# A change to a kernel

A Trainium2 kernel in raw Bass. Each change is traced through the code before it is run; then its result is given, and at the end why.

## The inputs

From the reference program:

~~~python
kernel_name = 'mk_gnn_resnorm_d2_gnn_r8_09f1d0'
~~~

The reference program's inputs, by name, type and shape:

~~~text
x: float32 [12500, 128]
src: int32 [200000]
dst: int32 [200000]
edge_type_8: int32 [200000]
L0_gnn_node_proj_w: float32 [128, 128]
L0_gnn_node_proj_b: float32 [128]
L0_gnn_edge_W: float32 [2, 8, 128, 128]
L0_gnn_edge_b: float32 [2, 8, 128]
L0_gnn_gru_wih: float32 [2, 384, 128]
L0_gnn_gru_whh: float32 [2, 384, 128]
L0_gnn_gru_bih: float32 [2, 384]
L0_gnn_gru_bhh: float32 [2, 384]
L0_gnn_out_w: float32 [128, 128]
L0_gnn_out_b: float32 [128]
L1_gnn_W1: float32 [128, 128]
L1_gnn_R1: float32 [128, 128]
L1_gnn_W2: float32 [128, 128]
L1_gnn_R2: float32 [128, 128]
L1_gnn_W3: float32 [128, 128]
L1_gnn_Wh: float32 [128, 128]
L1_gnn_bh: float32 [128]
~~~

## The kernel

This version passes the check below. Parts that the changes do not touch are left out, as marked.

~~~python
from contextlib import ExitStack
import concourse.bass as bass
from concourse import mybir
from concourse.alu_op_type import AluOpType as ALU
F32 = mybir.dt.float32
I32 = mybir.dt.int32
BF16 = mybir.dt.bfloat16
ACT = mybir.ActivationFunctionType
AX_X = mybir.AxisListType.X
P = 128
GROUP = 4
WINDOW_LOG2 = 7
WINDOW = 1 << WINDOW_LOG2
SLOTS = 24
TURN_GROUPS = SLOTS // GROUP
CHUNK = 512
TILES = CHUNK // P
WIDE = TILES
EPS = 1e-5
def gnn_kernel(nc, x, src, dst, edge_type, proj_w, proj_b, edge_w, gru_wih, gru_whh, gru_bih,
               gru_bhh, out_w, out_b, w1, r1, w2, r2, w3, wh, bh, out):
    nodes, feat = x.shape
    edges = src.shape[0]
    layers, types = edge_w.shape[0], edge_w.shape[1]
    gates = 3
    types_log2 = types.bit_length() - 1
    assert feat == P and types == 1 << types_log2 and types * P == 2 * CHUNK
    full_chunks = nodes // CHUNK
    tail_nodes = nodes - full_chunks * CHUNK
# ... lines 30 to 35 left out
    groups = edge_tiles // GROUP
    blocks = -(-edge_tiles // P)
# ... lines 38 to 40 left out
    last_groups = max(1, -(-(used_tiles - (turns - 1) * SLOTS) // GROUP))
    left_out = TURN_GROUPS - last_groups
    sums_width = nodes + WINDOW
    assert groups <= 512
    type_tables = [nc.dram_tensor(f"type_table{u}", (nodes, types * feat), F32, kind="Internal").ap() for u in range(2)]
    conv_tables = [nc.dram_tensor(f"conv_table{u}", (nodes, feat), F32, kind="Internal").ap() for u in range(2)]
    gathered = [t.rearrange("n (t d) -> (n t) d", t=types) for t in type_tables]
# ... lines 48 to 50 left out
    with ExitStack() as ctx:
        def sb(name, shape, dt=F32):
            return ctx.enter_context(nc.sbuf_tensor(name, shape, dt))
        def sem(name):
            return ctx.enter_context(nc.semaphore(name))
        sums = sb("sums", [P, 2, sums_width])
        idx = sb("idx", [P, edge_tiles], I32)
        offset = sb("offset", [P, edge_tiles])
        group_rows = sb("group_rows", [P, groups], I32)
        base_row = group_rows[0:1, :]
        window_row = group_rows[32:33, :]
        turn_ends = group_rows[64:65, 0:chunks + 1]
        plan_cell = sb("plan_cell", [1, 4], I32)
# ... lines 64 to 69 stand in the diff
        window_iota = sb("window_iota", [P, WINDOW])
        proj_wt = sb("proj_wt", [P, P])
        edge_wt = sb("edge_wt", [P, layers, types * P])
        gru_wt = sb("gru_wt", [P, layers, 2, gates * P])
        out_wt = sb("out_wt", [P, P])
        conv_w = sb("conv_w", [P, 6, P])
        proj_bias = sb("proj_bias", [P, 1])
        gate_bias = sb("gate_bias", [P, layers, 2, gates])
        rz_bias = sb("rz_bias", [P, layers, 2])
        bias_rows = sb("bias_rows", [1, 2, P])
        idx_ring = sb("idx_ring", [P, 2, SLOTS], I32)
        stat = sb("stat", [P, TILES, 6])
        moments = sb("moments", [P, TILES, 2])
        rstd = sb("rstd", [P, TILES])
        rows = sb("rows", [P, SLOTS, feat])
        onehot = sb("onehot", [P, 2, GROUP, WINDOW])
        onehot_bf16 = onehot[:, :, :, :].rearrange("p u t w -> p (u t w)").bitcast(BF16).rearrange(
            "p (u t w h) -> p u t w h", u=2, t=GROUP, h=2)[:, :, :, :, 1]
        nodes_region = sb("nodes_region", [P, (2 + 2 + 4) * CHUNK + WIDE * types * P])
        node_in = nodes_region[:, 0:2 * CHUNK].rearrange("p (u j d) -> p u j d", u=2, d=P)
        left = nodes_region[:, 2 * CHUNK:4 * CHUNK].rearrange("p (u n) -> p u n", u=2)
        tmp = nodes_region[:, 4 * CHUNK:8 * CHUNK].rearrange("p (u n) -> p u n", u=4)
        wide = nodes_region[:, 8 * CHUNK:8 * CHUNK + WIDE * types * P].rearrange("p (u n) -> p u n", u=WIDE)
        state_in = sb("state_in", [P, 2, CHUNK])
        state_out = sb("state_out", [P, 2, CHUNK])
        n_raw = layers * (types + 2 * gates) + 2
        raw_w = nodes_region[:, 0:n_raw * P].rearrange("p (k d) -> p k d", d=P)
        stage_words = blocks * P
# ... lines 98 to 101 left out
        extremes = sums_flat[:, 6 * stage_words:6 * stage_words + 2 * blocks].rearrange("p (k b) -> p k b", k=2)
        at_row = 6 * stage_words + 2 * blocks
# ... lines 104 to 109 left out
        group_row = row_part(2 * groups).rearrange("p (k n) -> p k n", k=2)
        turn_row = row_part(turns)
        before_row = row_part(chunks * turns).rearrange("p (c i) -> p c i", c=chunks)
        chunk_end_row = row_part(chunks)
        end_row = row_part(chunks + 1)
        check_row = row_part(chunks + turns)
        plan_row = row_part(8)
        bank = ctx.enter_context(nc.psum_tensor("bank", [P, 8, 512], F32))
        staged_zero = sem("staged_zero")
        edges_in = sem("edges_in")
        weights_in = sem("weights_in")
        raw_in = sem("raw_in")
        raw_turned = sem("raw_turned")
        raw_used = sem("raw_used")
        ident_zero = sem("ident_zero")
        const_ready = sem("const_ready")
        as_float = sem("as_float")
        turned = sem("turned")
        turn_out = sem("turn_out")
        ext_made = sem("ext_made")
# ... lines 130 to 135 stand in the diff
        group_done = sem("group_done")
        idx_ready = sem("idx_ready")
        onehot_ready = sem("onehot_ready")
        sums_added = sem("sums_added")
        windows_set = sem("windows_set")
        gate_passed = sem("gate_passed")
        row_landed = [sem(f"row_landed_{k}") for k in range(SLOTS)]
        phases_passed = {}
        def barrier(eng, name):
            n = phases_passed.get(name, 0) + 1
            phases_passed[name] = n
            eng.drain().then_inc(phase_done, 1)
            eng.wait_ge(phase_done, 5 * n)
        def gate(eng, *waits):
            for semaphore, count in waits:
                eng.wait_ge(semaphore, count)
                eng.sem_inc(gate_passed, 1)
        def width(c):
            return tail_nodes if isinstance(c, int) and c == full_chunks else CHUNK
# ... lines 155 to 157 left out
        def cols(c, n=None):
            return bass.ds(c * CHUNK, width(c) if n is None else n)
        def sweep(eng, stages):
            most = max(lag for _, lag in stages)
# ... lines 162 to 174 left out
        def reuse(eng, semaphore, c, depth=1, per=1, more=0):
            if not isinstance(c, int) or c >= depth:
                eng.wait_ge(semaphore, (c - depth) * per + (per if not more else more))
        def move_rows(eng, c, table, buf, load, semaphore):
            if width(c) == CHUNK:
                d = table[bass.ds(c * CHUNK, CHUNK), :].rearrange("(j p) d -> p j d", p=P)
                eng.dma_start(buf if load else d, d if load else buf).then_inc(semaphore, 16)
                return
            for j, at, n in tiles_of(c):
                d = table[c * CHUNK + at:c * CHUNK + at + n, :]
                buf_j = buf[0:n, j, :]
                eng.dma_start(buf_j if load else d, d if load else buf_j).then_inc(semaphore, 16)
        def moves(c, q):
            if isinstance(c, int):
# ... lines 189 to 200 stand in the diff
        last = blocks - 1
        last_full = full_rows - last * P
        assert 0 <= last_full < P and blocks * P >= edge_tiles
        def setup_sync(sp):
            sp.wait_ge(staged_zero, 3)
            for k, a in enumerate((dst, src, edge_type)):
                body = a[0:last * P * P].rearrange("(b p e) -> p b e", p=P, e=P)
                sp.dma_start(stage_int[:, k, 0:last, :], body).then_inc(edges_in, 16)
                if last_full:
                    sp.dma_start(stage_int[0:last_full, k, last, :],
                                 a[last * P * P:full_rows * P].rearrange("(p e) -> p e", e=P)).then_inc(edges_in, 16)
# ... lines 212 to 231 stand in the diff
            pool.iota(chunk_end_row, [[CHUNK, chunks]], base=CHUNK, channel_multiplier=0,
                      allow_small_or_imprecise_dtypes=True)
            pool.iota(window_iota0[:, :], [[1, WINDOW]], base=0, channel_multiplier=0,
                      allow_small_or_imprecise_dtypes=True).then_inc(const_ready, 1)
            pool.memset(zero[:, :], 0.0)
            pool.memset(eps[:, :], EPS)
            pool.memset(ones_bf16[:, :], 1.0)
            pool.memset(ones[:, :], 1.0).then_inc(const_ready, 1)
# ... lines 240 to 245 left out
        def block_tiles(b):
            return min(P, edge_tiles - b * P)
        def setup_vector(dve):
            dve.wait_ge(edges_in, 16 * n_edge_loads)
            for k in range(3):
                dve.tensor_copy(stage_f[:, k], stage_int[:, k]).then_inc(as_float, 1)
            dve.wait_ge(as_float, 3)
            dve.scalar_tensor_tensor(out=stage_type_f, in0=stage_src_f, scalar=float(types), in1=stage_type_f,
# ... lines 254 to 261 stand in the diff
                dve.tensor_copy(turn_to[k][:, b * P:b * P + block_tiles(b)],
                                bank[:, 4 + n % 4, 0:block_tiles(b)]).then_inc(turn_out, 1)
            for n in range(2 * blocks):
                b, k = n // 2, n % 2
                dve.wait_ge(ext_turned, n + 1)
                dve.tensor_copy(ext_row[:, k, b * P:(b + 1) * P], bank[0:1, 4 + n % 4, 0:P]).then_inc(ext_out, 1)
            dve.wait_ge(ext_out, 2 * blocks)
            for k, op in enumerate((ALU.min, ALU.max)):
                dve.tensor_reduce(group_row[:, k, :],
                                  ext_row[:, k, 0:edge_tiles].rearrange("p (g t) -> p g t", t=GROUP),
# ... lines 272 to 277 stand in the diff
                              AX_X, ALU.min).then_inc(group_step, 1)
            dve.wait_ge(group_step, 5)
            dve.tensor_reduce(plan_row[:, 0:1], group_row[:, 1, :], AX_X, ALU.max).then_inc(group_step, 1)
            dve.wait_ge(group_step, 6)
            dve.tensor_copy(plan_cell[0:1, 2:3], plan_row[:, 0:1]).then_inc(group_step, 1)
            dve.wait_ge(group_step, 7)
            dve.tensor_single_scalar(plan_cell[0:1, 3:4], plan_cell[0:1, 2:3], WINDOW_LOG2,
                                     ALU.logical_shift_right).then_inc(group_step, 1)
            dve.wait_ge(group_step, 8)
            dve.tensor_scalar(plan_cell[0:1, 0:1], plan_cell[0:1, 3:4], 1.0, None, ALU.add).then_inc(group_step, 1)
            shape = [1, chunks, turns]
            dve.tensor_tensor(before_row, turn_row.rearrange("p (c i) -> p c i", c=1).broadcast_to(shape),
                              chunk_end_row.rearrange("p (c i) -> p c i", i=1).broadcast_to(shape),
                              ALU.is_lt).then_inc(group_step, 1)
            dve.memset(end_row[:, 0:1], 0.0)
            dve.wait_ge(group_step, 10)
            dve.tensor_reduce(end_row[:, 1:chunks + 1], before_row, AX_X, ALU.add).then_inc(group_step, 1)
            dve.wait_ge(group_step, 11)
            dve.memset(end_row[:, chunks:chunks + 1], float(turns)).then_inc(group_step, 1)
            dve.wait_ge(group_step, 12)
            dve.tensor_copy(turn_ends, end_row).then_inc(group_step, 1)
            dve.tensor_tensor(check_row[:, 0:chunks], end_row[:, 1:chunks + 1], end_row[:, 0:chunks],
                              ALU.subtract).then_inc(group_step, 1)
            dve.tensor_tensor(check_row[:, chunks:chunks + turns - 1], turn_row[:, 1:turns],
                              turn_row[:, 0:turns - 1], ALU.subtract).then_inc(group_step, 1)
            dve.tensor_scalar(check_row[:, chunks + turns - 1:chunks + turns], plan_row[:, 0:1], -1.0,
                              float(WINDOW - 1), ALU.mult, ALU.add).then_inc(group_step, 1)
            dve.wait_ge(group_step, 16)
            dve.tensor_scalar(check_row[:, 0:chunks], check_row[:, 0:chunks], -1.0, None,
                              ALU.add).then_inc(group_step, 1)
            dve.wait_ge(group_step, 17)
# ... lines 309 to 323 stand in the diff
            pe.wait_ge(raw_used, n_raw)
            for n in range(2 * blocks):
                b, k = n // 2, n % 2
                if n >= 4:
                    pe.wait_ge(turn_out, n - 3)
                pe.transpose(bank[:, 4 + n % 4, 0:P], turn_from[k][:, b, :], ident[:, :]).then_inc(turned, 1)
            pe.wait_ge(ext_made, 2)
            pe.wait_ge(turn_out, 2 * blocks)
            for n in range(2 * blocks):
                b, k = n // 2, n % 2
# ... lines 334 to 342 stand in the diff
            return [(g, 1) for g in range(TURN_GROUPS)]
        def turn_tensor(pe, done, i, degrees):
            turn = pe.snap(pe.to_reg(done * turns + i))
            fewer = pe.snap(pe.to_reg(done * (turns - 1) + i)) if left_out else turn
            for g, count in turn_groups(i):
                pe.wait_ge(onehot_ready, turn * TURN_GROUPS + g + 1)
                pe.wait_ge(sums_added, turn * TURN_GROUPS + g + 1)
                if degrees:
                    for t in range(GROUP):
                        pe.matmul(bank[:, g % 2, WINDOW:2 * WINDOW], ones_bf16[:, :], onehot_bf16[:, g % 2, t, :],
                                  start=(t == 0), stop=(t == GROUP - 1))
                for t in range(GROUP):
                    k = g * GROUP + t
                    pe.wait_ge(row_landed[k], ((turn if g < last_groups else fewer) + 1) * 16)
                    mm = pe.matmul(bank[:, g % 2, 0:WINDOW], rows[:, k, :], onehot[:, g % 2, t, :],
                                   start=(t == 0), stop=(t == GROUP - 1))
                mm.then_inc(group_done, count)
        def turn_vector(dve, done, i, degrees):
            turn = dve.snap(dve.to_reg(done * turns + i))
# ... lines 362 to 364 left out
            def make(g, count):
                dve.wait_ge(group_done, turn * TURN_GROUPS + g + TURN_GROUPS - 1)
                tiles = offset[:, bass.ds((i * TURN_GROUPS + g) * GROUP, GROUP)]
                dve.tensor_tensor(
                    onehot[:, g % 2, :, :],
                    tiles.rearrange("p (t a) -> p t a", a=1).broadcast_to([P, GROUP, WINDOW]),
                    window_iota[:, :].rearrange("p (a w) -> p a w", a=1).broadcast_to([P, GROUP, WINDOW]),
# ... lines 372 to 374 left out
            def add(g, count):
                dve.wait_ge(group_done, turn * TURN_GROUPS + g + TURN_GROUPS + 1)
                dve.wait_ge(sums_added, turn * TURN_GROUPS + g + 2)
                to = sums[:, 0:planes, bass.ds(starts[g], WINDOW)]
                dve.tensor_tensor(to, to, bank[:, g % 2, 0:planes * WINDOW].rearrange(
                    "p (a w) -> p a w", a=planes), ALU.add).then_inc(sums_added, count)
            for g, count in in_turn:
                make(g, count)
                if g >= 1:
                    add(*in_turn[g - 1])
            add(*in_turn[-1])
# ... lines 386 to 388 left out
        def edge_pool(pool, number, rounds):
            def hand(i, u):
                pool.tensor_copy(idx_ring[:, u, :], idx[:, bass.ds(i * SLOTS, SLOTS)]).then_inc(idx_ready, 1)
            def take_turn(r, i, u):
                turn = pool.snap((rounds * number + r) * turns + i)
                for g, _ in turn_groups(i):
                    gate(pool, (group_done, turn * TURN_GROUPS + g + 1))
                    if g == 0:
                        gate(pool, (idx_ready, turn + 1))
                    if g == TURN_GROUPS - 1 and not (isinstance(i, int) and i == turns - 1):
                        hand(i + 1, 1 - u)
                    for k in range(g * GROUP, (g + 1) * GROUP):
# ... lines 401 to 403 left out
            with pool.Fori(0, rounds) as r:
                gate(pool, (group_done, pool.snap((rounds * number + r) * turns) * TURN_GROUPS + 1))
# ... lines 406 to 411 left out
        def edge_rounds(engine, eng, number, rounds):
# ... lines 413 to 420 left out
            elif engine == "vector":
                first_windows(eng)
                with eng.Fori(0, rounds) as r:
                    gate(eng, (windows_set, rounds * number + r + number + 1))
# ... lines 425 to 429 left out
                    eng.tensor_scalar(window_iota[:, :], window_iota[:, :], float(WINDOW), None, ALU.add)
                    eng.tensor_scalar(window_row, window_row, float(WINDOW), float(nodes), ALU.add,
# ... lines 432 to 449 left out
        def phase_sems(tag, names):
            return {name: sem(f"{tag}_{name}") for name in names}
        def type_bank(j, half, pairs):
            return (6 if pairs == 1 or j % 2 else 4) + half
        def type_rows_tensor(pe, ph, layer, pairs):
            def stage(c, q):
                pe.wait_ge(ph["left_ready"], c + 1)
                for j, at, n in tiles_of(c):
                    for h, copied in enumerate((ph["type_out_0"], ph["type_out_1"])):
                        if j >= pairs or not isinstance(c, int) or c >= 1:
                            pe.wait_ge(copied, c * TILES + (j - pairs + 1))
# ... lines 461 to 476 stand in the diff
                for j, at, n in tiles_of(c):
                    gate(sp, (ph["type_out_0"], c * TILES + j + 1), (ph["type_out_1"], c * TILES + j + 1))
                    sp.dma_start(table[bass.ds(c * CHUNK + at, n), :],
                                 wide[0:n, j, :]).then_inc(ph["type_stored"][j], 16)
            return stage
        def type_rows_end(sp, ph):
            for j in range(WIDE):
                sp.wait_ge(ph["type_stored"][j], 16 * (full_chunks + (j < tail_tiles)))
        project = phase_sems("project", ["x_turned", "xt_ready", "projected", "left_ready", "type_made",
                                         "type_out_0", "type_out_1"])
        def pair_sems(ph, tag, names, parts=2):
            for name in names:
                ph[name] = [sem(f"{tag}_{name}{u}") for u in range(parts)]
            return ph
        pair_sems(project, "project", ["x_in", "state_stored"])
        pair_sems(project, "project", ["type_stored"], WIDE)
# ... lines 493 to 497 left out
        def store_state(sp, ph, ready, buf):
            def stage(c, q):
                gate(sp, (ph[ready], c + 1))
                sp.dma_start(state_dram[:, cols(c)], buf[:, q, 0:width(c)]).then_inc(ph["state_stored"][q], 16)
            return stage
        def load_state(sp, ph, used):
            def stage(c, q):
                if not isinstance(c, int) or c >= 2:
                    gate(sp, (ph[used], c - 1))
                sp.dma_start(state_in[:, q, 0:width(c)], state_dram[:, cols(c)]).then_inc(ph["state_loaded"][q], 16)
            return stage
        def state_stores_end(sp, ph):
            for u in range(2):
                sp.wait_ge(ph["state_stored"][u], 16 * len(range(u, chunks, 2)))
        def left_free(eng, ph, c, q):
            if not isinstance(c, int) or c >= 2:
                eng.wait_ge(ph["type_made"], (c - 1) * (TILES * 2))
            buffer_stored(eng, ph["state_stored"], c, q)
        def nothing():
            pass
        def project_phase(engine, eng):
            ph = project
            if engine == "sync":
                def load(c, q):
                    if not isinstance(c, int) or c >= 2:
                        gate(eng, (ph["x_turned"], c - 1))
                    move_rows(eng, c, x, node_in[:, q], True, ph["x_in"][q])
                def end():
                    type_rows_end(eng, ph)
                    state_stores_end(eng, ph)
                return [(load, 0), (store_state(eng, ph, "left_ready", left), 2),
                        (type_rows_store(eng, ph, type_tables[0]), 3)], end
            if engine == "tensor":
                def turn(c, q):
                    wait_chunk(eng, ph, c, q)
                    reuse(eng, ph["xt_ready"], c)
                    for j, at, n in tiles_of(c):
                        mm = eng.transpose(bank[:, 2, at:at + n], node_in[0:n, q, j, :], ident[0:n, 0:n])
                    mm.then_inc(ph["x_turned"], 1)
                def proj(c, q):
                    n = width(c)
                    eng.wait_ge(ph["xt_ready"], c + 1)
# ... lines 540 to 562 stand in the diff
        def gru_tensor(pe, ph, layer):
            def stage(c, q):
                n = width(c)
                reuse(pe, ph["gates_free"], c)
                pe.wait_ge(ph["state_loaded"][q], (c - q) * 8 + 16)
                into = ((2, ((0, 0), (1, 0))), (3, ((0, 1), (1, 1))), (4, ((0, 2),)), (5, ((1, 2),)))
                for b, terms in into:
                    for k, (side, g) in enumerate(terms):
                        moving = state_in[:, q, 0:n] if side else sums[:, 0, cols(c)]
                        mm = pe.matmul(bank[:, b, 0:n], gru_wt[:, layer, side, g * P:(g + 1) * P], moving,
# ... lines 573 to 575 left out
        def gru_scalar_gates(act, ph, layer):
            def stage(c, q):
# ... lines 578 to 580 left out
                for g in range(2):
                    act.activation(tmp[:, g, 0:n], bank[:, 2 + g, 0:n], ACT.Sigmoid,
                                   bias=rz_bias[:, layer, g:g + 1]).then_inc(ph["rz_ready"], 1)
            return stage
        def gru_vector_candidate(dve, ph, layer):
            def stage(c, q):
# ... lines 587 to 589 left out
                dve.scalar_tensor_tensor(out=tmp[:, 2, 0:n], in0=bank[:, 5, 0:n],
                                         scalar=gate_bias[:, layer, 1, 2:3], in1=tmp[:, 0, 0:n],
                                         op0=ALU.add, op1=ALU.mult).then_inc(ph["cand_step"], 1)
                dve.wait_ge(ph["rz_ready"], c * 2 + 2)
                dve.wait_ge(ph["cand_step"], c + 1)
                dve.tensor_tensor(tmp[:, 2, 0:n], tmp[:, 2, 0:n], bank[:, 4, 0:n], ALU.add).then_inc(ph["gates_free"], 1)
            return stage
        def gru_scalar_tanh(act, ph, layer):
            def stage(c, q):
                n = width(c)
                act.wait_ge(ph["gates_free"], c + 1)
                act.activation(tmp[:, 3, 0:n], tmp[:, 2, 0:n], ACT.Tanh,
                               bias=gate_bias[:, layer, 0, 2:3]).then_inc(ph["cand_ready"], 1)
            return stage
        def gru_vector_blend(dve, ph, wait_left):
            def stage(c, q):
# ... lines 606 to 608 left out
                dve.tensor_tensor(tmp[:, 2, 0:n], state_in[:, q, 0:n], tmp[:, 3, 0:n],
                                  ALU.subtract).then_inc(ph["blend_step"], 1)
                dve.wait_ge(ph["blend_step"], c * 3 + 1)
                dve.tensor_tensor(tmp[:, 2, 0:n], tmp[:, 2, 0:n], tmp[:, 1, 0:n], ALU.mult).then_inc(ph["blend_step"], 1)
                dve.wait_ge(ph["blend_step"], c * 3 + 2)
                dve.tensor_tensor(tmp[:, 2, 0:n], tmp[:, 2, 0:n], tmp[:, 3, 0:n], ALU.add).then_inc(ph["blend_step"], 1)
                dve.wait_ge(ph["blend_step"], c * 3 + 3)
                dve.tensor_scalar(left[:, q, 0:n], tmp[:, 2, 0:n], 0.0, None, ALU.max).then_inc(ph["blended"], 1)
# ... lines 617 to 622 left out
        update1 = gru_phase("update1", ["type_made", "type_out_0", "type_out_1"])
        pair_sems(update1, "update1", ["type_stored"], WIDE)
        def update1_phase(engine, eng):
            ph = update1
            if engine == "sync":
                def end():
                    type_rows_end(eng, ph)
                    state_stores_end(eng, ph)
                return [(load_state(eng, ph, "blended"), 0), (store_state(eng, ph, "blended", left), 1),
                        (type_rows_store(eng, ph, type_tables[1]), 1)], end
            if engine == "tensor":
# ... lines 634 to 640 stand in the diff
                    eng.tensor_copy(sums[:, 0, cols(c)], zero[:, 0:1].broadcast_to([P, n]))
                def end():
                    eng.memset(sums[:, 0, nodes:sums_width], 0.0)
                return [(gru_vector_candidate(eng, ph, 0), 0),
                        (gru_vector_blend(eng, ph, lambda c, q: left_free(eng, ph, c, q)), 0), (clear, 0)], end
            return [], nothing
        def conv_rows_tensor(pe, ph, w, buf, wait_banks=None):
            def stage(c, q):
# ... lines 649 to 653 left out
                for j, at, m in tiles_of(c):
                    mm = pe.matmul(bank[0:m, 6, j * P:(j + 1) * P], buf(q)[:, at:at + m], conv_w[:, w, :],
# ... lines 656 to 658 left out
                pe.matmul(bank[:, 7, 0:n], conv_w[:, w, :], buf(q)[:, 0:n], start=True,
                          stop=True).then_inc(ph["loops_made"], 1)
            return stage
        def conv_rows_scalar(act, ph):
            def stage(c, q):
# ... lines 664 to 667 left out
                for m, j0, j1 in [(P, 0, TILES)] if n == CHUNK else [(m, j, j + 1) for j, _, m in tiles_of(c)]:
                    op = act.copy(wide[0:m, q, j0 * P:j1 * P], bank[0:m, 6, j0 * P:j1 * P])
                op.then_inc(ph["table_out"], 1)
                act.wait_ge(ph["loops_made"], c + 1)
                act.copy(sums[:, 0, cols(c)], bank[:, 7, 0:n]).then_inc(ph["loops_out"], 1)
            return stage
        def conv_rows_store(sp, ph, table):
            def stage(c, q):
                gate(sp, (ph["table_out"], c + 1))
                move_rows(sp, c, table, wide[:, q, 0:CHUNK].rearrange("p (j d) -> p j d", d=P), False,
                          ph["table_stored"][q])
            return stage
        def stores_end(sp, sems):
            for u in range(2):
                sp.wait_ge(sems[u], 16 * moves(chunks - 1, u))
        def norm_vector(dve, ph, b):
            def stage(c, q):
# ... lines 685 to 687 left out
                spans = [(P, 0, TILES)] if width(c) == CHUNK else [(m, j, j + 1) for j, _, m in tiles]
                for m, j0, j1 in spans:
                    r = node_in[0:m, q, j0:j1, :]
                    op = dve.tensor_tensor(r, r, bank[0:m, b, j0 * P:j1 * P].rearrange("p (j d) -> p j d", d=P), ALU.add)
                op.then_inc(ph["norm_step"], 1)
                dve.wait_ge(ph["norm_step"], c * 3 + 1)
                for j, _, m in tiles:
                    op = dve.bn_stats(stat[0:m, j, :], node_in[0:m, q, j, :])
                op.then_inc(ph["norm_step"], 1)
                gate(dve, (ph["norm_step"], c * 3 + 2))
                for j, _, m in tiles:
# ... lines 699 to 705 left out
                for j, _, m in tiles:
# ... lines 707 to 710 left out
        def norm_scalar(act, ph):
            def stage(c, q):
                act.wait_ge(ph["norm_step"], c * 3 + 3)
                for m, j0, j1 in [(P, 0, TILES)] if width(c) == CHUNK else [(m, j, j + 1) for j, _, m in tiles_of(c)]:
# ... lines 715 to 717 left out
        def normed_store(sp, ph, table):
            def stage(c, q):
                gate(sp, (ph["normed"], c + 1))
                move_rows(sp, c, table, node_in[:, q], False, ph["normed_stored"][q])
            return stage
        def load_again(sp, ph, table):
            def stage(c, q):
                if not isinstance(c, int) or c >= 2:
                    turned_too = [(ph["normed_turned"], c - 1)] if ph is update2 else []
                    gate(sp, (ph["normed_stored"][q], (c - q) * 8), *turned_too)
                move_rows(sp, c, table, node_in[:, q], True, ph["x_in"][q])
            return stage
        def out_rows_tensor(pe, ph, b, w, bias, lag_sem, wait_bank=None):
            def stage(c, q):
# ... lines 732 to 736 left out
                for j, at, m in tiles_of(c):
                    pe.matmul(bank[0:m, b, j * P:(j + 1) * P], left[:, q, at:at + m], w, start=True, stop=False)
                    mm = pe.matmul(bank[0:m, b, j * P:(j + 1) * P], ones[0:1, 0:m], bias, start=False, stop=True)
# ... lines 740 to 745 left out
        def scaled_buf(q):
            return wide[:, q, CHUNK:2 * CHUNK]
        def update2_phase(engine, eng):
            ph = update2
            if engine == "sync":
                def end():
                    stores_end(eng, ph["normed_stored"])
                    stores_end(eng, ph["table_stored"])
                    state_stores_end(eng, ph)
                return [(load_state(eng, ph, "blended"), 0), (load_again(eng, ph, x), 0),
                        (normed_store(eng, ph, x1_dram), 1), (store_state(eng, ph, "kept", state_out), 2),
                        (conv_rows_store(eng, ph, conv_tables[0]), 3)], end
            if engine == "tensor":
# ... lines 759 to 761 left out
                def turn(c, q):
# ... lines 763 to 765 left out
                    for j, at, m in tiles_of(c):
                        mm = eng.transpose(bank[:, 7, at:at + m], node_in[0:m, q, j, :], ident[0:m, 0:m])
# ... lines 768 to 772 left out
                return [(conv_rows_tensor(eng, ph, 0, scaled_buf, conv_banks), 3),
                        (out_rows_tensor(eng, ph, 6, out_wt[:, :], bias_rows[0:1, 0, :], ph["blended"], rows_bank), 1),
                        (gru_tensor(eng, ph, 1), 0), (turn, 2)], nothing
            if engine == "scalar":
# ... lines 777 to 779 left out
                def keep(c, q):
# ... lines 781 to 783 left out
                    eng.copy(state_out[:, q, 0:n], bank[:, 7, 0:n]).then_inc(ph["kept"], 1)
                return [(conv_rows_scalar(eng, ph), 3), (dinv, 0), (norm_scalar(eng, ph), 1),
                        (gru_scalar_gates(eng, ph, 1), 0), (gru_scalar_tanh(eng, ph, 1), 0), (keep, 2)], nothing
            if engine == "vector":
                def invert(c, q):
                    eng.reciprocal(sums[:, 1, cols(c)], sums[:, 1, cols(c)]).then_inc(ph["inverted"], 1)
                def scale(c, q):
# ... lines 791 to 794 left out
                    eng.tensor_tensor(scaled_buf(q)[:, 0:n], bank[:, 7, 0:n], sums[:, 1, cols(c)],
                                      ALU.mult).then_inc(ph["scaled"], 1)
                def end():
                    eng.tensor_single_scalar(idx[:, :], idx[:, :], types_log2, ALU.logical_shift_right)
                blend = gru_vector_blend(eng, ph, lambda c, q: reuse(eng, ph["rows_made"], c, 2))
                return [(invert, 0), (norm_vector(eng, ph, 6), 1), (gru_vector_candidate(eng, ph, 1), 0), (blend, 0),
                        (scale, 2)], end
            return [], nothing
# ... lines 803 to 807 left out
        def conv_phase(engine, eng, k):
            ph, root, nxt = convs[k], 2 * k + 1, 2 * k + 2
            keeps = k == 0
            if engine == "sync":
                def end():
                    stores_end(eng, ph["table_stored"])
                    if keeps:
                        state_stores_end(eng, ph)
                keep = [(store_state(eng, ph, "kept", state_out), 1)] if keeps else []
                return [(load_state(eng, ph, "root_made"), 0)] + keep + [(conv_rows_store(eng, ph, conv_tables[(k + 1) % 2]), 1)], end
            if engine == "tensor":
                def root_term(c, q):
# ... lines 820 to 822 left out
                    eng.matmul(bank[:, 2 + q, 0:n], conv_w[:, root, :], state_in[:, q, 0:n], start=True,
                               stop=True).then_inc(ph["root_made"], 1)
                return [(root_term, 0), (conv_rows_tensor(eng, ph, nxt, lambda q: left[:, q]), 1)], nothing
            if engine == "scalar":
                def keep(c, q):
# ... lines 828 to 830 left out
                    eng.activation(state_out[:, q, 0:n], tmp[:, q, 0:n], ACT.Relu).then_inc(ph["kept"], 1)
                return ([(keep, 0)] if keeps else []) + [(conv_rows_scalar(eng, ph), 1)], nothing
            if engine == "vector":
                def end(c, q):
                    n = width(c)
                    if keeps:
                        reuse(eng, ph["kept"], c, 2)
                    eng.tensor_tensor(tmp[:, q, 0:n], sums[:, 0, cols(c)], sums[:, 1, cols(c)],
                                      ALU.mult).then_inc(ph["conv_step"], 1)
                    eng.wait_ge(ph["conv_step"], c * 2 + 1)
                    eng.wait_ge(ph["root_made"], c + 1)
                    eng.tensor_tensor(tmp[:, q, 0:n], tmp[:, q, 0:n], bank[:, 2 + q, 0:n],
                                      ALU.add).then_inc(ph["conv_step"], 1)
                    eng.wait_ge(ph["conv_step"], c * 2 + 2)
                    reuse(eng, ph["loops_made"], c, 2)
                    eng.scalar_tensor_tensor(out=left[:, q, 0:n], in0=tmp[:, q, 0:n], scalar=0.0,
                                             in1=sums[:, 1, cols(c)], op0=ALU.max,
                                             op1=ALU.mult).then_inc(ph["scaled"], 1)
                return [(end, 0)], nothing
            return [], nothing
        final = phase_sems("final", ["conv_out", "rows_made", "norm_step", "rstd_ready", "normed"])
        pair_sems(final, "final", ["x_in", "normed_stored"])
        def final_phase(engine, eng):
# ... lines 854 to 857 left out
            if engine == "tensor":
                return [(out_rows_tensor(eng, ph, 6, conv_w[:, 5, :], bias_rows[0:1, 1, :], ph["conv_out"]), 0)], nothing
            if engine == "scalar":
                return [(norm_scalar(eng, ph), 1)], nothing
            if engine == "vector":
# ... lines 863 to 867 left out
                return [(last_conv, 0), (norm_vector(eng, ph, 6), 1)], nothing
            return [], nothing
        phases = [update1_phase, update2_phase, lambda e, eng: conv_phase(e, eng, 0),
                  lambda e, eng: conv_phase(e, eng, 1), final_phase]
        def following(engine, eng):
            for number, phase in enumerate(phases):
                stages, end = phase(engine, eng)
# ... lines 875 to 883 left out
                end()
                if number < len(phases) - 1:
                    barrier(eng, engine)
        def apart(engine, eng):
            rounds = eng.snap(eng.value_load(plan_cell[0:1, 0:1], min_val=1, max_val=nodes // WINDOW + 2))
            for number, phase in enumerate(phases):
                edge_rounds(engine, eng, number, rounds)
                barrier(eng, engine)
                stages, end = phase(engine, eng)
                if stages:
                    sweep(eng, stages)
                end()
                if number < len(phases) - 1:
                    barrier(eng, engine)
        def passes(engine, eng):
            stages, end = project_phase(engine, eng)
            if stages:
                sweep(eng, stages)
            end()
# ... lines 903 to 906 left out
            barrier(eng, engine)
            ordered = eng.snap(eng.value_load(plan_cell[0:1, 1:2], min_val=0, max_val=1))
            passed = phases_passed[engine]
            with eng.If_eq(eng.to_reg(ordered), 1):
                following(engine, eng)
            phases_passed[engine] = passed
            with eng.Else():
                apart(engine, eng)
        block = ctx.enter_context(nc.Block())
# ... lines 916 to 944 stand in the diff
        'L1_gnn_W1', 'L1_gnn_R1', 'L1_gnn_W2', 'L1_gnn_R2', 'L1_gnn_W3', 'L1_gnn_Wh', 'L1_gnn_bh']
def kernel(**inputs):
    import numpy as _np
    import concourse.bacc as _bacc
    from concourse import mybir as _mybir
    from concourse.bass_utils import run_bass_kernel_spmd as _run
    nc = _bacc.Bacc("TRN2", target_bir_lowering=False, num_devices=1)
    arrays, args = {}, []
    for name in _INS:
        a = _np.ascontiguousarray(inputs[name])
        arrays[f"in_{name}"] = a
        args.append(nc.dram_tensor(f"in_{name}", a.shape, _mybir.dt.from_np(a.dtype), kind="ExternalInput").ap())
    shape = tuple(inputs["x"].shape)
    args.append(nc.dram_tensor("out_0", shape, _mybir.dt.float32, kind="ExternalOutput").ap())
# ... lines 959 to 961 left out
~~~

## The check

Each version is built for the chip and then run in the instruction-level simulator with its race detector on. The run must end, and the outputs must be finite and agree with the reference within bounds. A version can fail by a data race, a semaphore race, a deadlock, NaN or inf, wrong values, a read of memory that it has not written, or a refusal by the build. The simulator fills memory that was never written with NaN and refuses most reads of bytes that still belong to an earlier tile. The race detector takes semaphore waits and drains, with what follows from them, as order. Queue order serves between TensorE's matmuls and transposes, except in the row-tile case below; on another engine it does not order a compute instruction's write after an earlier compute instruction's read, whatever the distance. It also counts as data races, when nothing orders them, two engines on one PSUM bank and 32-partition quadrant, reads included; two matmuls from different row tiles of one tiling mode into one bank and quadrant; and two Pool instructions in which different Q7 cores both read or both write the same 16 partitions, the cores being counted from each operand's start partition. A wait on an engine's compute instruction covers its earlier compute instructions. Most reads of SBUF or PSUM bytes last written under another tensor's name are refused, padding included.

## Change 1, to the kernel above

~~~diff
--- before.py
+++ after.py
@@ -64,6 +64,7 @@
         ident = sb("ident", [P, P])
         ones = sb("ones", [P, P])
         ones_bf16 = sb("ones_bf16", [P, P], BF16)
+        base_float = sb("base_float", [1, groups])
         zero = sb("zero", [P, 1])
         eps = sb("eps", [P, 1])
         window_iota0 = sb("window_iota0", [P, WINDOW])
@@ -130,6 +131,7 @@
         ext_turned = sem("ext_turned")
         ext_out = sem("ext_out")
         group_step = sem("group_step")
+        base_kept = sem("base_kept")
         base_spread = sem("base_spread")
         phase_done = sem("phase_done")
         dinv_ready = sem("dinv_ready")
@@ -189,12 +191,14 @@
                 return sum(1 if width(k) == CHUNK else tail_tiles for k in range(q, c + 1, 2))
             return None
         conv_ws = [w1, r1, w2, r2, w3, wh]
-        raw_blocks = [(proj_w, proj_wt[:, :]), (out_w, out_wt[:, :])]
+        raw_blocks = [proj_wt[:, :], out_wt[:, :]]
+        raw_loads = [(0, 1, proj_w), (1, 1, out_w)]
         for layer in range(layers):
-            raw_blocks += [(edge_w[layer, t], edge_wt[:, layer, t * P:(t + 1) * P]) for t in range(types)]
+            raw_loads.append((len(raw_blocks), types, edge_w[layer].rearrange("t o i -> o t i")))
+            raw_blocks += [edge_wt[:, layer, t * P:(t + 1) * P] for t in range(types)]
             for k, w in enumerate((gru_wih, gru_whh)):
-                raw_blocks += [(w[layer, g * P:(g + 1) * P, :], gru_wt[:, layer, k, g * P:(g + 1) * P])
-                               for g in range(gates)]
+                raw_loads.append((len(raw_blocks), gates, w[layer].rearrange("(g o) i -> o g i", g=gates)))
+                raw_blocks += [gru_wt[:, layer, k, g * P:(g + 1) * P] for g in range(gates)]
         assert len(raw_blocks) == n_raw <= 32
         def raw_bank(k):
             return bank[:, k // 4, (k % 4) * P:(k % 4 + 1) * P]
@@ -212,20 +216,17 @@
                 if rest_edges:
                     sp.dma_start(stage_int[last_full:last_full + 1, k, last, 0:rest_edges],
                                  a[full_rows * P:edges].rearrange("(p e) -> p e", p=1)).then_inc(edges_in, 16)
-            for k, (block_in, _) in enumerate(raw_blocks):
-                sp.dma_start(raw_w[:, k, :], block_in).then_inc(raw_in, 16)
+            for k, n, block_in in raw_loads:
+                sp.dma_start(raw_w[:, k:k + n, :] if n > 1 else raw_w[:, k, :], block_in).then_inc(raw_in, 16)
             for k, w in enumerate(conv_ws):
                 sp.dma_start(conv_w[:, k, :], w).then_inc(weights_in, 16)
             sp.dma_start(proj_bias[:, :], proj_b.rearrange("(p a) -> p a", a=1)).then_inc(weights_in, 16)
-            for layer in range(layers):
-                for k, b in enumerate((gru_bih, gru_bhh)):
-                    for g in range(gates):
-                        sp.dma_start(gate_bias[:, layer, k, g:g + 1],
-                                     b[layer, g * P:(g + 1) * P].rearrange("(p a) -> p a", a=1)).then_inc(weights_in, 16)
+            for k, b in enumerate((gru_bih, gru_bhh)):
+                sp.dma_start(gate_bias[:, :, k, :], b.rearrange("l (g p) -> p l g", g=gates)).then_inc(weights_in, 16)
             for k, b in enumerate((out_b, bh)):
                 sp.dma_start(bias_rows[0:1, k, :], b.rearrange("(a n) -> a n", a=1)).then_inc(weights_in, 16)
         n_edge_loads = 3 * (1 + (last_full > 0) + (rest_edges > 0))
-        n_weight_loads = len(conv_ws) + 1 + layers * 2 * gates + 2
+        n_weight_loads = len(conv_ws) + 1 + 2 + 2
         def setup_pool(pool):
             for k, value in enumerate((nodes, 0, 0)):
                 pool.memset(stage_int[:, k, last, :], value).then_inc(staged_zero, 1)
@@ -254,8 +255,6 @@
                                      op0=ALU.mult, op1=ALU.add).then_inc(as_float, 1)
             dve.tensor_reduce(extremes[:, 0, :], stage_dst_f, AX_X, ALU.min).then_inc(ext_made, 1)
             dve.tensor_reduce(extremes[:, 1, :], stage_dst_f, AX_X, ALU.max).then_inc(ext_made, 1)
-            dve.wait_ge(weights_in, 16 * n_weight_loads)
-            dve.tensor_tensor(rz_bias[:, :, :], gate_bias[:, :, 0, 0:2], gate_bias[:, :, 1, 0:2], ALU.add)
             for n in range(2 * blocks):
                 b, k = n // 2, n % 2
                 dve.wait_ge(turned, n + 1)
@@ -272,6 +271,7 @@
                                   AX_X, op).then_inc(group_step, 1)
             dve.wait_ge(group_step, 2)
             dve.tensor_copy(base_row, group_row[:, 0, :]).then_inc(group_step, 1)
+            dve.tensor_copy(base_float[:, :], group_row[:, 0, :]).then_inc(base_kept, 1)
             dve.tensor_tensor(group_row[:, 1, :], group_row[:, 1, :], group_row[:, 0, :],
                               ALU.subtract).then_inc(group_step, 1)
             dve.tensor_reduce(turn_row, group_row[:, 0, :].rearrange("p (i g) -> p i g", g=TURN_GROUPS),
@@ -309,15 +309,17 @@
             dve.tensor_reduce(plan_row[:, 1:2], check_row, AX_X, ALU.min).then_inc(group_step, 1)
             dve.wait_ge(group_step, 18)
             dve.tensor_scalar(plan_cell[0:1, 1:2], plan_row[:, 1:2], 0.0, None, ALU.is_ge).then_inc(group_step, 1)
+            dve.wait_ge(weights_in, 16 * n_weight_loads)
+            dve.tensor_tensor(rz_bias[:, :, :], gate_bias[:, :, 0, 0:2], gate_bias[:, :, 1, 0:2], ALU.add)
             dve.wait_ge(base_spread, 1)
             dve.wait_ge(turn_out, 2 * blocks)
             by_group = offset[:, :].rearrange("p (g t) -> p g t", t=GROUP)
             dve.tensor_tensor(by_group, by_group,
-                              bank[:, 3, 0:groups].rearrange("p (g a) -> p g a", a=1).broadcast_to([P, groups, GROUP]),
+                              bank[:, 0, 0:groups].rearrange("p (g a) -> p g a", a=1).broadcast_to([P, groups, GROUP]),
                               ALU.subtract).then_inc(group_step, 1)
         def setup_tensor(pe):
             pe.wait_ge(const_ready, 3)
-            pe.wait_ge(raw_in, 16 * n_raw)
+            pe.wait_ge(raw_in, 16 * len(raw_loads))
             for k in range(n_raw):
                 pe.transpose(raw_bank(k), raw_w[:, k, :], ident[:, :]).then_inc(raw_turned, 1)
             pe.wait_ge(as_float, 4)
@@ -334,9 +336,7 @@
                 if n >= 4:
                     pe.wait_ge(ext_out, n - 3)
                 pe.transpose(bank[0:1, 4 + n % 4, 0:P], extremes[:, k, b:b + 1], ident[:, :]).then_inc(ext_turned, 1)
-            pe.wait_ge(group_step, 2)
-            pe.matmul(bank[:, 3, 0:groups], ones[0:1, :], group_row[0:1, 0, :], start=True,
-                      stop=True).then_inc(base_spread, 1)
+            pe.wait_ge(ext_out, 2 * blocks)
         def turn_groups(i):
             if isinstance(i, int) and i == turns - 1:
                 return [(g, 1 + (left_out if g == last_groups - 1 else 0)) for g in range(last_groups)]
@@ -461,16 +461,15 @@
                         pe.matmul(bank[0:n, type_bank(j, h, pairs), :], left[:, q, at:at + n], edge_wt[:, layer, h * CHUNK:(h + 1) * CHUNK],
                                   start=True, stop=True).then_inc(ph["type_made"], 1)
             return stage
-        def type_rows_copy(eng, ph, halves, pairs):
+        def type_rows_copy(act, ph, pairs):
             def stage(c, q):
                 for j, at, n in tiles_of(c):
                     if not isinstance(c, int) or c >= 1:
-                        eng.wait_ge(ph["type_stored"][j], c * 16)
-                    for half in halves:
-                        eng.wait_ge(ph["type_made"], (c * TILES + j) * 2 + half + 1)
-                        copy = eng.copy if eng is nc.scalar else eng.tensor_copy
-                        copy(wide[0:n, j, half * CHUNK:(half + 1) * CHUNK],
-                             bank[0:n, type_bank(j, half, pairs), :]).then_inc(ph[("type_out_0", "type_out_1")[half]], 1)
+                        act.wait_ge(ph["type_stored"][j], c * 16)
+                    for half, out_sem in enumerate((ph["type_out_0"], ph["type_out_1"])):
+                        act.wait_ge(ph["type_made"], (c * TILES + j) * 2 + half + 1)
+                        act.copy(wide[0:n, j, half * CHUNK:(half + 1) * CHUNK],
+                                 bank[0:n, type_bank(j, half, pairs), :]).then_inc(out_sem, 1)
             return stage
         def type_rows_store(sp, ph, table):
             def stage(c, q):
@@ -540,23 +539,28 @@
                     reuse(eng, ph["left_ready"], c)
                     eng.matmul(bank[:, 3, 0:n], proj_wt[:, :], tmp[:, q, 0:n], start=True,
                                stop=True).then_inc(ph["projected"], 1)
-                return [(turn, 0), (proj, 1), (type_rows_tensor(eng, ph, 0, 2), 2)], nothing
+                def end():
+                    eng.wait_ge(base_kept, 1)
+                    eng.matmul(bank[:, 0, 0:groups], ones[0:1, :], base_float[:, :], start=True,
+                               stop=True).then_inc(base_spread, 1)
+                return [(turn, 0), (proj, 1), (type_rows_tensor(eng, ph, 0, 2), 2)], end
             if engine == "vector":
+                return [], nothing
+            if engine == "scalar":
                 def keep(c, q):
                     n = width(c)
                     eng.wait_ge(ph["x_turned"], c + 1)
                     reuse(eng, ph["projected"], c, 2)
-                    eng.tensor_copy(tmp[:, q, 0:n], bank[:, 2, 0:n]).then_inc(ph["xt_ready"], 1)
-                return [(keep, 0), (type_rows_copy(eng, ph, [0], 2), 2)], nothing
-            if engine == "scalar":
+                    eng.copy(tmp[:, q, 0:n], bank[:, 2, 0:n]).then_inc(ph["xt_ready"], 1)
                 def relu(c, q):
                     n = width(c)
                     eng.wait_ge(ph["projected"], c + 1)
                     left_free(eng, ph, c, q)
                     eng.activation(left[:, q, 0:n], bank[:, 3, 0:n], ACT.Relu,
                                    bias=proj_bias[:, 0:1]).then_inc(ph["left_ready"], 1)
-                return [(relu, 1), (type_rows_copy(eng, ph, [1], 2), 2)], nothing
+                return [(keep, 0), (relu, 1), (type_rows_copy(eng, ph, 2), 2)], nothing
             def end():
+                eng.wait_ge(group_step, 18)
                 eng.memset(sums[:, 0, :], 0.0)
                 eng.memset(sums[:, 1, :], 1.0)
             return [], end
@@ -634,7 +638,7 @@
                 return [(gru_tensor(eng, ph, 0), 0), (type_rows_tensor(eng, ph, 1, 1), 1)], nothing
             if engine == "scalar":
                 return [(gru_scalar_gates(eng, ph, 0), 0), (gru_scalar_tanh(eng, ph, 0), 0),
-                        (type_rows_copy(eng, ph, [0, 1], 1), 1)], nothing
+                        (type_rows_copy(eng, ph, 1), 1)], nothing
             if engine == "vector":
                 def clear(c, q):
                     n = width(c)
@@ -916,29 +920,26 @@
         @block.sync
         def _(sp):
             setup_sync(sp)
-            barrier(sp, "sync")
+            gate(sp, (raw_turned, n_raw))
             passes("sync", sp)
         @block.gpsimd
         def _(pool):
             setup_pool(pool)
-            barrier(pool, "pool")
             passes("pool", pool)
         @block.scalar
         def _(act):
-            for k, (_, to) in enumerate(raw_blocks):
+            for k, to in enumerate(raw_blocks):
                 act.wait_ge(raw_turned, min(k // 4 * 4 + 4, n_raw))
                 act.copy(to, raw_bank(k)).then_inc(raw_used, 1)
-            barrier(act, "scalar")
+            act.wait_ge(weights_in, 16 * n_weight_loads)
             passes("scalar", act)
         @block.vector
         def _(dve):
             setup_vector(dve)
-            barrier(dve, "vector")
             passes("vector", dve)
         @block.tensor
         def _(pe):
             setup_tensor(pe)
-            barrier(pe, "tensor")
             passes("tensor", pe)
 _INS = ['x', 'src', 'dst', 'edge_type_8', 'L0_gnn_node_proj_w', 'L0_gnn_node_proj_b', 'L0_gnn_edge_W',
         'L0_gnn_gru_wih', 'L0_gnn_gru_whh', 'L0_gnn_gru_bih', 'L0_gnn_gru_bhh', 'L0_gnn_out_w', 'L0_gnn_out_b',
~~~

### Trace

1. The hunks, in order.
 - SBUF gains `base_float` [1, groups]; a semaphore `base_kept` is added.
 - `raw_blocks` becomes a list of targets. `raw_loads` lists 2 + layers·3 DMAs into `raw_w`, the layers' ones moving several blocks each.
 - `setup_sync` issues those loads and two `gate_bias` loads. `n_weight_loads` becomes 6+1+2+2 = 11.
 - `setup_vector` moves the `rz_bias` add later and copies the group bases to `base_float`. The spread is read from bank 0 instead of bank 3.
 - `setup_tensor` waits on `len(raw_loads)`, drops the spread matmul and ends on `ext_out`.
 - `type_rows_copy` runs on Scalar only. The projection's `keep` moves from Vector to Scalar, and the spread matmul moves to Tensor's `end`.
 - Pool's `end` gains `group_step >= 18` before the memsets of `sums`.
 - All five setup barriers go; sync gains a gate on `raw_turned`, and Scalar a wait on `weights_in`.

2. Raw loads. With `types * P == 2 * CHUNK`, types is 8. The n_raw formula with layers 2 gives 2·(8+6)+2 = 30, and `raw_loads` has 2+2·3 = 8 entries covering 1+1+2·(8+3+3) = 30 blocks. Tensor waits 16·8, the full total, so every load has landed. `edge_w[layer].rearrange("t o i -> o t i")` fits `raw_w[:, k:k+8, :]`, partition first. The gate form fits [P, 3, P] likewise.

3. Bias loads. `gate_bias[:, :, k, :]` is [P, layers, 3]; the source "p l g" has the same shape. The count is conv 6, `proj_bias` 1, two here, two rows: 11 DMAs, matching the constant. Short runs make this slow (one descriptor per element), 768 elements each, far below the per-engine descriptor ceiling the Trainium skill gives in its DMA page. No value problem follows.

4. What did the removed barriers order? First, `nodes_region`. `raw_w` occupies 30·128 = 3840 words; `node_in` is words 0–1023, `left` 1024–2047, `tmp` 2048–4095. Sync writes `node_in` only after `gate(sp, (raw_turned, n_raw))`, so all 30 transposes have read `raw_w`. Scalar writes `tmp` after `x_turned`, which Tensor raises after its raw transposes, and `left` later still. `wide` starts at word 4096, outside `raw_w`.

5. Next, PSUM. Raw blocks fill banks 0–7. Tensor passes `pe.wait_ge(raw_used, n_raw)` before touching anything again, so Scalar's reads are over. Staging transposes use banks 4–7, read by Vector; the new `pe.wait_ge(ext_out, 2 * blocks)`, with the earlier `turn_out` wait, closes them before `type_rows_tensor` writes banks 4–7 with pairs = 2. Project uses banks 2 and 3. Bank 0 gets the spread matmul in `end`, and Vector reads it after `base_spread`. Does Tensor write bank 0 again meanwhile? The next writer is in the edge rounds, after the remaining `barrier(eng, engine)` in `passes`, which Vector joins only after its subtraction.

6. `base_float` is written on Vector after `group_step >= 2`, read after `base_kept >= 1`. It is fp32 on partition 0, like `ones[0:1, :]`. Vector then waits for `base_spread`, but Tensor's route to it needs Scalar and sync only: Scalar's `weights_in` and the `project` chain. No cycle with Vector is visible.

7. `keep` on Scalar: `eng.copy` from PSUM bank 2 to SBUF is legal. Its lags are 0, 1 and 2 against Tensor's 0, 1 and 2. `relu` for one chunk needs `projected`, produced after that chunk's `xt_ready`, which its earlier `keep` stage gave. The sweep body is partly left out; nothing shown deadlocks.

8. Last, `sums`. The setup scratch lies there: `extremes = sums_flat[:, 6 * stage_words:...]`, then `at_row = 6 * stage_words + 2 * blocks` starts the rows made by `row_part`, among them `turn_row`, `check_row`, `plan_row`. The body of `row_part` is left out, but `at_row` continues directly past `extremes`. Pool clears both planes of `sums`. Which `group_step` value marks the last scratch read?

9. Counting increments on Vector: two reductions into `group_row`, 2; `base_row` copy, 3 (`base_float` raises another semaphore); subtraction, 4; `turn_row`, 5; `plan_row[:, 0:1]`, 6; copy to `plan_cell`, 7; shift, 8; add, 9; `before_row`, 10; `end_row` reduction, 11; its last-cell memset, 12; `turn_ends`, 13; three `check_row` writes, 14 to 16; the -1 step, 17; `tensor_reduce(plan_row[:, 1:2], check_row, ...)`, 18. The waits 2, 5, 6, 7, 8, 10, 11, 12, 16, 17, 18 in the code agree with this count.

10. After `dve.wait_ge(group_step, 18)` comes `dve.tensor_scalar(plan_cell[0:1, 1:2], plan_row[:, 1:2], 0.0, None, ALU.is_ge)`, which raises 19. It reads `plan_row`, still scratch in `sums`. Pool waits `eng.wait_ge(group_step, 18)` too, then issues its memsets. Both engines are released by the same increment; 19 is waited for by nobody on Pool.

11. Could something else hold Pool? It has no projection stages, so `passes` goes from `setup_pool` straight to `end()`. The old barrier made Pool wait for Vector's drain; it is gone. The Trainium skill's overview states that engines run in parallel and synchronise only through semaphores, so the read and the clearing write on partition 0 have no order. Whichever plane the row falls in, one of the two memsets covers it. An early clear would also let `ordered` come out from 0 or 1 instead of the minimum.

12. The remaining reads fare better: `end_row` and `turn_row` are last read by 16, `check_row` by 18, and Tensor's reads of the staging precede `ext_out`. `rz_bias` and `by_group` use no `sums` bytes. Phase barriers lose one arrival on all five engines, so `5 * n` stays consistent.

13. Forecast: the buffers and banks freed by the removed barriers are otherwise covered, but Pool's threshold is one short. Vector's read of `plan_row[:, 1:2]` and Pool's memset of `sums` are unordered on every schedule, and the detector should report that before any wrong value matters. The residual doubt is the unseen `row_part` body.

Verdict before the run: it fails with a data race (chance of passing: 6 in 100).

### Result

The version was refused by the build.

~~~text
ValueError: Your last dimension for in_L0_gnn_gru_bih ap.ap=[[1, 128], [128, 6]] isn't contiguous! This results in O(n) DMAs for 1 element each. Fix or silence with `dma_start(..., allow_slow_non_contiguous=True)` or `with nc.allow_non_contiguous_dma(reason=...)`, which add [1, 1] padding
  line 960, in kernel: gnn_kernel(nc, *args)
  line 920, in gnn_kernel: @block.sync
  line 922, in _: setup_sync(sp)
  line 225, in setup_sync: sp.dma_start(gate_bias[:, :, k, :], b.rearrange("l (g p) -> p l g", g=gates)).then_inc(weights_in, 16)
~~~

## Trying a fix

The message refuses the first `gate_bias` load: the source `in_L0_gnn_gru_bih` becomes `[[1, 128], [128, 6]]`. The 128 partitions step one element; layers and gates, 2·3, merge into six elements with step 128. The last dimension therefore has no contiguous run. The change's `"l (g p) -> p l g"` set this off, and the `gru_bhh` load of the same loop would meet it next. Each source needs a contiguous last dimension; silencing the refusal would step round the check. One column per load, with its `a=1` dimension, supplies this, as `proj_bias` does. That makes 2·2·3 = 12 bias loads, so `n_weight_loads` must be 6+1+12+2 = 21. Step 10 names another fault: `plan_row[:, 1:2]` is read by increment 19, while Pool waits for 18; its wait needs 19.

~~~diff
--- before.py
+++ after.py
@@ -223,9 +223,12 @@
             sp.dma_start(proj_bias[:, :], proj_b.rearrange("(p a) -> p a", a=1)).then_inc(weights_in, 16)
             for k, b in enumerate((gru_bih, gru_bhh)):
-                sp.dma_start(gate_bias[:, :, k, :], b.rearrange("l (g p) -> p l g", g=gates)).then_inc(weights_in, 16)
+                for layer in range(layers):
+                    for g in range(gates):
+                        sp.dma_start(gate_bias[:, layer, k, g:g + 1],
+                                     b[layer, g * P:(g + 1) * P].rearrange("(p a) -> p a", a=1)).then_inc(weights_in, 16)
             for k, b in enumerate((out_b, bh)):
                 sp.dma_start(bias_rows[0:1, k, :], b.rearrange("(a n) -> a n", a=1)).then_inc(weights_in, 16)
         n_edge_loads = 3 * (1 + (last_full > 0) + (rest_edges > 0))
-        n_weight_loads = len(conv_ws) + 1 + 2 + 2
+        n_weight_loads = len(conv_ws) + 1 + layers * 2 * gates + 2
         def setup_pool(pool):
             for k, value in enumerate((nodes, 0, 0)):
@@ -561,5 +564,5 @@
                 return [(keep, 0), (relu, 1), (type_rows_copy(eng, ph, 2), 2)], nothing
             def end():
-                eng.wait_ge(group_step, 18)
+                eng.wait_ge(group_step, 19)
                 eng.memset(sums[:, 0, :], 0.0)
                 eng.memset(sums[:, 1, :], 1.0)
~~~

Every bias load again has the form that built before, and the Scalar and Vector waits follow the new total of 21 loads. Increment 19 comes before Vector's wait for `base_spread` and needs nothing from Pool, so the higher threshold closes no cycle. It orders the last scratch read before the clears. The grouped raw loads keep contiguous rows. What remains is the left-out sweep and scratch layout, or an ordering that a removed barrier alone gave. Chance of passing: 82 in 100.

The patched version passed the check.

The run confirms that the build accepts the patched version and the check passes; it was not run on a chip. The bias hunk only quiets the refusal: the twelve loads still fetch 1,536 single elements, and two merged loads are given up. What it "supplies" is a source whose last dimension steps 1, not a longer run per transfer. The wait for 19 orders Pool's clears; no run tested it alone. "needs nothing from Pool" is false: Tensor's transposes before it wait for `const_ready`. Pool raises that before its own wait for 19, so no cycle closes.

## Why change 1 failed

In this raw Bass kernel, the builder rejects a last dimension that steps more than one element, unless the slow pattern is explicitly allowed; that rule comes from the message. The DMA page of the Trainium skill gives the cost behind it: a strided last dim lowers to one descriptor per element. Before the change, each of these loads took the 128 consecutive elements of one gate, so the source's last dimension stepped 1. The destination takes one element per partition, which leaves each element a transfer of its own.

On a chip. The build refuses this version, so no program exists and nothing reaches a chip.

The trace in hindsight. Step 3 went wrong. It wrote "one descriptor per element" and closed on "No value problem follows", weighing only speed and the descriptor ceiling. It assumed that a slow pattern builds, without working out the source's last step, although the replaced lines in the diff took 128 consecutive elements per load.

Step 6's "needs Scalar and sync only" leaves out Tensor's waits on Pool (`const_ready`) and on Vector (such as `ext_out` and `base_kept`). Vector raises its own before it waits for `base_spread`, so the step's conclusion of no cycle holds.

Steps 8 to 11 named a second fault, the missing order between the last `plan_row` read and Pool's memsets. The count to 19 holds, and the patched version waits for it. Step 13 and the verdict forecast a data race as the failure, and that was wrong: the build refused the version first. Whether the detector would have reported a wait for 18 was therefore not run.

To carry over. When small DMA loads of a raw Bass kernel are merged through a `rearrange`, compute the step of the source's last dimension that is larger than 1: if it steps more than one element, this builder refuses the load unless the slow pattern is explicitly allowed.
